# A change to a kernel

A Trainium2 kernel in raw Bass. Each change is traced through the code before it is run; then its result is given, and at the end why.

## The inputs

From the reference program:

~~~python
kernel_name = 'mk_macaron_d1_jaxref_r4_230e6f'
~~~

The reference program's inputs, by name, type and shape:

~~~text
L0_attn_X: float32 [1, 4096, 256]
L0_attn_Wq: float32 [256, 256]
L0_attn_Wk: float32 [256, 256]
L0_attn_Wv: float32 [256, 256]
L0_attn_Wo: float32 [256, 256]
L0_attn_We: float32 [32, 256]
L0_ffn_w_gate: float32 [704, 256]
L0_ffn_w_up: float32 [704, 256]
L0_ffn_w_down: float32 [256, 704]
~~~

## The kernel

This version passes the check below. Parts that the changes do not touch are left out, as marked.

~~~python
from contextlib import ExitStack, contextmanager
import numpy as np
import concourse.bass as bass
from concourse import mybir
F32 = mybir.dt.float32
F32R = mybir.dt.float32r
I32 = mybir.dt.int32
ALU = mybir.AluOpType
ACT = mybir.ActivationFunctionType
AX = mybir.AxisListType
P = 128
T = 4096
# ... lines 13 to 15 left out
H = 16
DK = D // H
DE = D // 8
I = 704
# ... lines 20 to 23 left out
QB = 512
NQB = T // QB
KT = T // P
QT = QB // P
KB = T // 512
STEPS = H * NQB
# ... lines 30 to 32 left out
class Chain:
    def __init__(self, eng, sem):
        self.eng, self.sem, self.base, self.n = eng, sem, 0, 0
# ... lines 36 to 38 left out
    def settle(self):
        if not is_first(self.base) or self.n:
            self.eng.wait_ge(self.sem, self.base + self.n)
# ... lines 42 to 55 left out
def in_pairs(eng, count, body):
    for b in range(2):
        body(b, b % 2)
    with eng.Fori(2, count - 2, 2) as b:
# ... lines 60 to 63 left out
def has_next(b):
    return not isinstance(b, int) or b + 1 < NQB
# ... lines 66 to 75 left out
def weights_phase(nc, sem, weights, ident, x_all, x_in, stats, out_w):
    wg, wu, wd, wq, wk, wv, wo, we = weights
    with ExitStack() as ctx:
        sb = lambda name, shape, dt=F32: ctx.enter_context(nc.sbuf_tensor(name, shape, dt))
# ... lines 80 to 82 left out
        raw = [sb(f"raw{m}", [P, width]) for m, width in enumerate(WIDTH)]
        xn = [sb(f"w_xn{m}", [P, width]) for m, width in enumerate(WIDTH)]
        step_sb = [sb(f"w_step{m}", [P, width]) for m, width in enumerate(WIDTH)]
        scale_sb = [sb(f"w_scale{m}", [P, nb]) for m, nb in enumerate(NB)]
        raw_attn = [sb(f"raw_attn{n}", [P, KD, D]) for n in range(4)]
        raw_e = sb("raw_e", [DE, D])
        around = sb("w_around", [P, 2])
# ... lines 90 to 125 left out
        with nc.Block() as block:
# ... lines 127 to 140 left out
            def _(pool):
# ... lines 142 to 150 left out
                for m in range(2):
                    pool.wait_ge(step_ready, m + 1)
                    pool.tensor_tensor(xn[m][:, :], xn[m][:, :], step[m], ALU.add).then_inc(back_chain, 1)
# ... lines 154 to 158 left out
            def _(dve):
# ... lines 160 to 188 left out
                dve.tensor_tensor(xn[2][:, :], xn[2][:, :], step[2], ALU.add).then_inc(down_chain, 1)
# ... lines 190 to 219 left out
            def _(act):
# ... lines 221 to 223 left out
                def high(u):
                    act.wait_ge(w_turned, u + 1)
                    act.activation(units[u][3], turned(u), ACT.Copy).then_inc(w_hi_ready, 1)
# ... lines 227 to 243 left out
def norm_scales(dve, link, norm, var_ready, root_ready):
    stats, mean, var, tmp, rstd, root = norm
    me, mo = stats[:, :, 1], stats[:, :, 4]
    link(dve.tensor_tensor(mean, me, mo, ALU.add))
# ... lines 248 to 250 left out
    link(dve.tensor_tensor(var, stats[:, :, 2], stats[:, :, 5], ALU.add))
    link(dve.tensor_scalar(var, var, 1.0 / D, EPS, ALU.mult, ALU.add))
    dve.scalar_tensor_tensor(out=var, in0=tmp, scalar=0.25, in1=var, op0=ALU.mult, op1=ALU.add).then_inc(var_ready, 1)
# ... lines 254 to 258 left out
    link(dve.tensor_scalar(tmp, tmp, -0.5, 1.5, ALU.mult, ALU.add))
# ... lines 260 to 262 left out
def ffn_phase(nc, sem, tag, x_all, norm, ident, reload, w, out, saves, x_spill):
    stats, mean, var, tmp, rstd, root = norm
    with ExitStack() as ctx:
        sb = lambda name, shape, dt=F32: ctx.enter_context(nc.sbuf_tensor(name + tag, shape, dt))
# ... lines 267 to 270 left out
        xc, sg = sb("xc", [P, D]), sb("sg", [P, I])
        src, xn, step, dst = [[sb(f"{name}{n}", [P, width]) for n in range(2)] for name, width in [("src", J), ("xn", J), ("step", J), ("dst", JP)]]
        scale = [sb(f"scale{n}", [P, NJ]) for n in range(2)]
        around = sb("around", [P, 2])
        xt_hi, xt_lo = sb("xt_hi", [P, KD, P], F32R), sb("xt_lo", [P, KD, P], F32R)
        ht_hi, ht_lo = [[sb(f"ht_{part}{n}", [P, KI, P], F32R) for n in range(2)] for part in ("hi", "lo")]
# ... lines 277 to 297 left out
        def run(eng, rounds, chains=()):
# ... lines 299 to 301 left out
            with eng.Fori(first, last, 2) as t, ExitStack() as counts:
# ... lines 303 to 312 left out
        with nc.Block() as block:
            @block.sync
            def _(sp):
                if out is not None:
                    ov = out.rearrange("a (t p) d -> (a t) p d", p=P)
                    with sp.Fori(0, TT) as t:
# ... lines 319 to 321 left out
                else:
# ... lines 323 to 325 left out
                    with sp.Fori(0, TT) as t:
# ... lines 327 to 330 left out
            def _(pool):
# ... lines 332 to 336 left out
                def joint_back(t, n):
# ... lines 338 to 340 left out
                    chain(pool.tensor_tensor(xn[n][:, cols], xn[n][:, cols], step[n][:, cols], ALU.add))
# ... lines 342 to 354 left out
            def _(dve):
# ... lines 356 to 375 left out
                def residual(t):
                    dve.wait_ge(dn_ready, t + 1)
                    dve.scalar_tensor_tensor(out=x_all[:, t, :], in0=y_banks[side(t)], scalar=0.5, in1=x_all[:, t, :],
                                             op0=ALU.mult, op1=ALU.add).then_inc(x_done, 1)
# ... lines 380 to 427 left out
                def joint_back(t, n):
                    cols = slice(D, J)
                    dve.wait_ge(step_ready, t + X_LEAD + 1)
                    chain(dve.tensor_tensor(xn[n][:, cols], xn[n][:, cols], step[n][:, cols], ALU.add))
# ... lines 432 to 467 left out
            def _(act):
                act.wait_ge(var_ready, 1)
                act.activation(root, var, ACT.Sqrt).then_inc(root_ready, 1)
                def x_norm(t, n):
# ... lines 472 to 477 left out
                    act.activation(src[n][:, 0:D], xc[:, :], ACT.Copy, scale=rstd[:, bass.ds(t, 1)]).then_inc(xh_ready, 1)
# ... lines 479 to 485 left out
                def x_hi(t):
# ... lines 487 to 489 left out
                    act.activation(xt_hi[:, :, :].rearrange("p a b -> p (a b)"), xt_ps[:, 0:D], ACT.Copy).then_inc(xhi_ready, 1)
# ... lines 491 to 495 left out
                def h_hi(t):
# ... lines 497 to 499 left out
                    act.activation(three(ht_hi[side(t)]), ht_view[side(t)], ACT.Copy).then_inc(hhi_ready, 1)
# ... lines 501 to 594 left out
def projection_phase(nc, sem, x_all, norm, ident, w, v_all, scratch, x_spilled):
    stats, mean, var, tmp, rstd, root = norm
    with ExitStack() as ctx:
        sb = lambda name, shape, dt=F32: ctx.enter_context(nc.sbuf_tensor(name, shape, dt))
        xh = sb("p_xh", [P, QT, D])
        xt_hi, xt_lo = [[sb(f"p_xt_{part}{n}", [P, KD, QB], F32R) for n in range(2)] for part in ("hi", "lo")]
        s_hi, s_lo = [[sb(f"p_s_{part}{n}", [P, 6, QB], F32R) for n in range(2)] for part in ("hi", "lo")]
        xt_ps = ctx.enter_context(nc.psum_tensor("p_xt_ps", [P, KD, QB], F32))
# ... lines 603 to 614 left out
        with nc.Block() as block:
            @block.sync
            def _(sp):
                def body(b, n):
                    cols = slice(b * QB, (b + 1) * QB) if isinstance(b, int) else bass.ds(b * QB, QB)
# ... lines 620 to 631 left out
                in_pairs(sp, NQB, body)
                for n in range(2):
                    sp.wait_ge(saved[n], 16 * SAVES * NQB // 2)
                sp.wait_ge(x_spilled, 16 * TT)
            @block.vector
            def _(dve):
# ... lines 638 to 664 left out
                in_pairs(dve, NQB, body)
            @block.scalar
            def _(act):
                act.wait_ge(var_ready, 1)
                act.activation(root, var, ACT.Sqrt).then_inc(root_ready, 1)
                def x_hi(b, n):
# ... lines 671 to 673 left out
                    act.activation(xt_hi[n][:, :, :], xt_ps[:, :, :], ACT.Copy).then_inc(xhi_ready, 1)
                def body(b, n):
                    if not isinstance(b, int) or b >= 2:
                        act.wait_ge(saved[n], 8 * SAVES * (b - n))
                    for i, (bank, scale, slot) in enumerate(SPLITS):
# ... lines 679 to 683 left out
                        act.activation(s_hi[n][:, slot, :], out_ps[:, bank, :], ACT.Copy, scale=scale).then_inc(hi_ready, 1)
                    for v, bank in enumerate(V_BANKS):
                        act.wait_ge(out_ready, NP * b + len(PROD) + 1 + v)
                        for i in range(2):
                            last = act.activation(v_all[:, :, b * QT + 2 * v + i, :],
                                                  out_ps[:, bank, i * D:(i + 1) * D].rearrange("p (h i) -> p h i", h=H), ACT.Copy)
                        last.then_inc(v_copied, 1)
                x_hi(0, 0)
                in_pairs(act, NQB, body)
            @block.tensor
            def _(pe):
                def turn(b):
                    pe.wait_ge(xh_ready, b + 1)
                    if not is_first(b):
                        pe.wait_ge(xlo_ready, b)
                    for k in range(KD):
                        for j in range(QT):
                            last = pe.transpose(xt_ps[:, k, j * P:(j + 1) * P], xh[:, j, k * P:(k + 1) * P], ident[:, :])
                    last.then_inc(xt_ready, 1)
                def body(b, n):
                    pe.wait_ge(xlo_ready, b + 1)
                    for name, col, bank in PROD:
                        if bank == NEXT_AFTER and has_next(b):
                            turn(b + 1)
                        if not is_first(b):
                            pe.wait_ge(lo_ready, NS * (b - 1) + SPLIT_BY[bank])
                            if bank == V_BANKS[1]:
                                pe.wait_ge(v_copied, 2 * b)
                        cols = slice(col, col + P)
                        for k in range(KD):
                            last = three_products(pe, out_ps[:, bank, :], w[name + "_hi"][:, k, cols], w[name + "_lo"][:, k, cols],
                                                  xt_hi[n][:, k, :], xt_lo[n][:, k, :], k == 0, k == KD - 1)
                        last.then_inc(out_ready, 1)
                    for v, bank in enumerate(V_BANKS):
                        if v == 1:
                            pe.wait_ge(lo_ready, NS * b + SPLIT_BY[bank])
                        for i in range(2):
                            tok = slice((2 * v + i) * P, (2 * v + i + 1) * P)
                            for k in range(KD):
                                last = three_products(pe, out_ps[:, bank, i * D:(i + 1) * D], xt_hi[n][:, k, tok], xt_lo[n][:, k, tok],
                                                      w["v_hi"][:, k, :], w["v_lo"][:, k, :], k == 0, k == KD - 1)
                        last.then_inc(out_ready, 1)
                turn(0)
                in_pairs(pe, NQB, body)
COARSE = 3
RING = 8
GROUP = 4
PAIRS = KT // 2
NG = PAIRS // GROUP
UNITS = QT * KB
AHEAD = 16
WAVES = ["CCfffCfffCffffff", "fffCffffffCfffCC"]
CHUNKS = 3
def group_of_waves():
    waves, tiles, products, ended = [], [0, 0], [0, 0], []
    count = 0
    for k in range(len(WAVES[0])):
        wave = []
        for r in range(2):
            if WAVES[r][k] == "C":
                wave.append((r, None, products[r], count))
                products[r] += 1
                count += 1
            else:
                tile, chunk = divmod(tiles[r], CHUNKS)
                wave.append((r, tile, chunk, None))
                tiles[r] += 1
                if chunk == CHUNKS - 1:
                    ended.append((tile, r))
        waves.append(wave)
    return waves, ended
GROUP_WAVES, TILES_ENDED = group_of_waves()
UNITS_IN_GROUP = len(WAVES[0]) * 2 - 2 * GROUP * CHUNKS
TILES_IN_GROUP = 2 * GROUP
SUMS_AFTER = TILES_IN_GROUP - 1
INVERT_AFTER = 7
HALF = P // 2
M_ROW = 2 * DK
class Sums:
    ROWS = DK + 1
# ... lines 764 to 774 stand in the diff
        sp.wait_ge(self.total_ready, s + 2)
        sp.dma_start(self.few[:, :], self.total[DK:DK + 1, :]).then_inc(self.few_loaded, 16)
    def save_inverse(self, sp, s):
        sp.wait_ge(self.inv_ready, s + 1)
        sp.dma_start(self.inverses[bass.ds(s, 1), :].rearrange("s (p c) -> (s p) c", p=DK), self.few[:, :]).then_inc(self.inv_saved, 16)
    def spread_inverse(self, sp, s):
        sp.wait_ge(self.inv_saved, 16 * (s + 1))
        sp.dma_start(self.wide[:, :], self.inverses[bass.ds(s, 1), :].to_broadcast([DK, QB])).then_inc(self.spread, 16)
    def store(self, sp, head, block, stored):
# ... lines 784 to 796 stand in the diff
    def multiply(self, eng, s):
        eng.wait_ge(self.spread, 16 * (s + 1))
        eng.tensor_tensor(self.wide[:, :], self.total[0:DK, :], self.wide[:, :], ALU.mult).then_inc(self.result_ready, 1)
def attention_phase(nc, sem, v_all, scratch, sums, first_keys, probs, reload):
    with ExitStack() as ctx:
        sb = lambda name, shape, dt=F32: ctx.enter_context(nc.sbuf_tensor(name, shape, dt))
        key_a, key_b = [[first, sb(f"key_{name}1", [P, T // 2], F32R)] for first, name in zip(first_keys, "ab")]
        key_c = sb("key_c", [P, T // 2], F32R)
        query_a, query_b, query_c = [[sb(f"query_{part}{n}", [P, QB], F32R) for n in range(2)] for part in "abc"]
        max_query = [sb(f"max_query{n}", [P, QB], F32R) for n in range(2)]
        vh = [sb(f"vh{n}", [P, KT, 32]) for n in range(2)]
        tops = [sb(f"tops{n}", [P, QT, KB]) for n in range(2)]
        neg_max = [sb(f"neg_max{n}", [P, QT], F32R) for n in range(2)]
        fine = [ctx.enter_context(nc.psum_tensor(f"fine{n}", [P, 2, QB], F32)) for n in range(2)]
        coarse = [ctx.enter_context(nc.psum_tensor(f"coarse{n}", [P, 512], F32)) for n in range(COARSE)]
        o_ps = ctx.enter_context(nc.psum_tensor("o_ps", [P, QB], F32))
        half_rows = lambda r, first, count: slice(r * HALF + first, r * HALF + first + count)
        first_banks = [bank[:, :] for bank in coarse] + [fine[n][:, r, :] for n in range(2) for r in range(2)]
        def every_other(rows, r):
            return rows.rearrange("d (b two c) -> two d b c", two=2, c=P)[r]
        def in_blocks(rows):
            return rows.bitcast(F32).rearrange("d (b c) -> d b c", c=P)
        def where(s):
            if isinstance(s, int):
                return slice(s // NQB * DK, (s // NQB + 1) * DK), slice(s % NQB * QB, (s % NQB + 1) * QB)
            return bass.ds((s // NQB) % H * DK, DK), bass.ds(s % NQB * QB, QB)
        def load_operand_a(eng, n, buffers, s, loaded):
            rows, cols = where(s)
            for r in range(2):
                for i in range(2):
                    eng.dma_start(buffers[n][half_rows(r, i * DK, DK), :].bitcast(F32), scratch["q_hi"][rows, cols]).then_inc(loaded[n], 16)
                eng.dma_start(buffers[n][half_rows(r, DE, DE), :].bitcast(F32), scratch["c_query"][0:DE, cols]).then_inc(loaded[n], 16)
        filled, v_filled = sem("filled"), sem("v_filled")
        c_loaded = [sem(f"c_loaded{n}") for n in range(3)]
        k_loaded, kb_loaded = [[sem(f"{name}_loaded{n}") for n in range(2)] for name in ("k", "kb")]
        q_loaded = [sem(f"q_loaded{n}") for n in range(2)]
        mq_loaded, m_loaded = [[sem(f"{name}_loaded{n}") for n in range(2)] for name in ("mq", "m")]
        v_ready = sem("v_ready")
        fine_ready, probs_ready, pv_done = sem("fine_ready"), sem("probs_ready"), sem("pv_done")
        coarse_ready, tops_ready, neg_ready = sem("coarse_ready"), sem("tops_ready"), sem("neg_ready")
        TILES = 2 * PAIRS
        FINE = len(fine)
        P_LEAD, V_LEAD = UNITS + AHEAD, RING // GROUP
        C_DMAS, K_DMAS, KB_DMAS, Q_DMAS, MQ_DMAS, M_DMAS = 16 * 2, 16 * 4, 16 * 2, 16 * 10, 16 * 6, 16 * 2 * QT
        def steps(body):
            for s in range(STEPS):
                head, block = divmod(s, NQB)
                body(s, s % 2, head % 2, head // 2, NQB - block)
        def within(s):
            return not isinstance(s, int) or s < STEPS
        with nc.Block() as block:
            @block.gpsimd
            def _(pool):
                link = Chain(pool, filled)
                for n in range(2):
                    link(pool.memset(query_b[n][:, :].bitcast(F32), 0.0))
                for n in range(2):
                    link(pool.memset(key_b[n][:, :].bitcast(F32), 0.0))
                    for r in range(2):
                        link(pool.memset(key_b[n][half_rows(r, M_ROW, 1), :].bitcast(F32), 1.0))
                link = Chain(pool, v_filled)
                for n in range(2):
                    link(pool.memset(vh[n][:, :, :], 0.0))
# ... lines 860 to 865 stand in the diff
                    sums.add_quarters(pool, s)
                pool.sem_inc(sums.total_ready, 1)
                load_v(0, 0)
# ... lines 869 to 881 stand in the diff
                def load_keys_b(n, head):
                    for r in range(2):
                        src = scratch["k_hi"][head * DK:(head + 1) * DK, :]
                        sp.dma_start(in_blocks(key_b[n][half_rows(r, 0, DK), :]), every_other(src, r)).then_inc(kb_loaded[n], 16)
                def load_keys_a(n, head):
                    for r in range(2):
                        for i, name in enumerate(("k_hi", "k_lo")):
                            src = scratch[name][head * DK:(head + 1) * DK, :]
                            sp.dma_start(in_blocks(key_a[n][half_rows(r, i * DK, DK), :]), every_other(src, r)).then_inc(k_loaded[n], 16)
                def load_queries(n, s):
                    load_operand_a(sp, n, query_a, s, q_loaded)
                    load_others(n, s)
                def load_others(n, s):
                    rows, cols = where(s)
                    for r in range(2):
                        sp.dma_start(query_c[n][half_rows(r, 0, HALF), :].bitcast(F32), scratch["c_query"][DE:DE + HALF, cols]).then_inc(q_loaded[n], 16)
                        sp.dma_start(query_b[n][half_rows(r, 0, DK), :].bitcast(F32), scratch["q_lo"][rows, cols]).then_inc(q_loaded[n], 16)
                def load_max(s, n):
                    sp.wait_ge(neg_ready, s + 1)
                    with nc.allow_non_contiguous_dma(reason="the maxima lie one to a partition"):
                        for r in range(2):
                            for j in range(QT):
                                sp.dma_start(query_b[n][half_rows(r, M_ROW, 1), j * P:(j + 1) * P].bitcast(F32),
                                             neg_max[n][:, j:j + 1].bitcast(F32)).then_inc(m_loaded[n], 16)
                load_keys_a(0, 0)
                sp.wait_ge(k_loaded[0], K_DMAS)
                sp.wait_ge(c_loaded[0], C_DMAS)
                sp.wait_ge(mq_loaded[0], MQ_DMAS)
                load_operand_a(sp, 1, max_query, 1, mq_loaded)
                sp.wait_ge(filled, 2)
                load_queries(0, 0)
                sp.wait_ge(filled, 5)
                load_keys_b(0, 0)
                load_keys_a(1, 1)
                sp.wait_ge(filled, 8)
                load_keys_b(1, 1)
                sp.wait_ge(coarse_ready, UNITS)
                load_operand_a(sp, 0, max_query, 2, mq_loaded)
                load_max(0, 0)
                def step(s, half, before_last, last):
                    sp.wait_ge(probs_ready, P_LEAD + TILES * s)
                    if within(s + 1):
                        load_operand_a(sp, 1 - half, query_a, s + 1, q_loaded)
                    if before_last is not None:
                        sums.save_inverse(sp, s - 2)
                    if before_last is not None and not is_first(s - 2):
                        sp.wait_ge(sums.stored, 16 * (s - 2))
                    if within(s + 1):
                        load_others(1 - half, s + 1)
                    if before_last is not None:
                        sums.spread_inverse(sp, s - 2)
                        sp.wait_ge(sums.result_ready, s - 1)
                    if last:
                        sums.copy_sum(sp, s - 1)
                    if before_last is not None:
                        head, block = before_last
                        sums.store(sp, head, slice(block * QB, (block + 1) * QB) if isinstance(block, int) else bass.ds(block * QB, QB), sums.stored)
                    if within(s + 1):
                        load_max(s + 1, 1 - half)
                    if within(s + 3):
                        sp.wait_ge(coarse_ready, UNITS * (s + 2))
                        load_operand_a(sp, 1 - half, max_query, s + 3, mq_loaded)
                step(0, 0, None, False)
                step(1, 1, None, True)
                for block in range(2):
                    step(block + 2, block, (0, block), True)
                for head in range(H - 1):
                    with sp.Fori(0 if head else 1, NQB // 2) as i:
                        for half in range(2):
                            block = 2 * i + half
                            step(sp.snap(head * NQB + block + 2), half, (head, block), True)
                    if head + 2 < H:
                        load_keys_a(head % 2, head + 2)
                        load_keys_b(head % 2, head + 2)
                for block in range(NQB - 2):
                    step((H - 1) * NQB + block + 2, block % 2, (H - 1, block), True)
                    if block == 0:
                        sp.wait_ge(v_ready, H)
                    for dst, src, loaded in reload[block]:
                        sp.dma_start(dst, src).then_inc(loaded, 16)
                sums.save_inverse(sp, STEPS - 2)
                sp.wait_ge(sums.stored, 16 * (STEPS - 2))
                sums.spread_inverse(sp, STEPS - 2)
            @block.tensor
            def _(pe):
                def first_scores(idx):
                    for i in (idx, idx + 1):
                        if i >= len(first_banks):
                            pe.wait_ge(tops_ready, i - len(first_banks) + 1)
                    for i in (idx, idx + 1):
                        coarse_product(first_banks[i % len(first_banks)], i // UNITS, 0, i % UNITS // KB, i % 2, i % KB // 2).then_inc(coarse_ready, 1)
                def coarse_product(bank, n, keys, q, r, kb):
                    return pe.matmul(bank, max_query[n][half_rows(r, 0, HALF), q * P:(q + 1) * P],
                                     key_a[keys][half_rows(r, 0, HALF), kb * 512:(kb + 1) * 512], start=True, stop=True)
                def wait_for_bank(t, n, idx):
                    if idx == 0:
                        pe.wait_ge(mq_loaded[n], MQ_DMAS * ((t - n) // 2 + 1))
                    pe.wait_ge(tops_ready, UNITS * t + idx - COARSE + 1)
                def score_chunk(half, kp, i, r, chunk):
                    cols = slice(i * P, (i + 1) * P)
                    keys, query = [(key_a[kp], query_a[half]), (key_c, query_c[half]), (key_b[kp], query_b[half])][chunk]
                    rows = half_rows(r, 0, HALF if chunk < CHUNKS - 1 else M_ROW + 1)
                    return pe.matmul(fine[i % 2][:, r, :], keys[rows, cols], query[rows, :], start=chunk == 0, stop=chunk == CHUNKS - 1)
                def times_v(s, kp, g):
                    pe.wait_ge(probs_ready, P_LEAD + TILES * s + TILES_IN_GROUP * (g + 1))
                    if g == 0:
                        pe.wait_ge(sums.ot_ready, s + 1)
                    for j in range(2 * GROUP):
                        kt, part = 2 * GROUP * g + j, j % 4
                        last = pe.matmul(o_ps[32 * part:32 * (part + 1), :], vh[kp][:, kt, :], probs[:, kt // 2 % RING, kt % 2, :],
                                         start=g == 0 and j < 4, stop=g == NG - 1 and j >= 4)
                    last.then_inc(pv_done, 1)
                pe.sem_inc(pv_done, V_LEAD)
                pe.wait_ge(k_loaded[0], K_DMAS)
                pe.wait_ge(c_loaded[0], C_DMAS)
                pe.wait_ge(mq_loaded[0], MQ_DMAS)
                for idx in range(0, UNITS, 2):
                    first_scores(idx)
                pe.wait_ge(mq_loaded[1], MQ_DMAS)
                for idx in range(UNITS, UNITS + AHEAD, 2):
                    first_scores(idx)
                for n in range(1, 3):
                    pe.wait_ge(c_loaded[n], C_DMAS)
                pe.wait_ge(tops_ready, UNITS + AHEAD)
                def body(s, half, kp, hp, ends):
                    pe.wait_ge(q_loaded[half], Q_DMAS * (s // 2 + 1))
                    pe.wait_ge(v_ready, 2 * hp + kp + 1)
                    if ends == NQB:
                        pe.wait_ge(kb_loaded[kp], KB_DMAS * (hp + 1))
                    for g in range(NG):
                        unit = AHEAD + UNITS_IN_GROUP * g
                        t, n, keys = (s + 1, 1 - half, 1 - kp if ends == 1 else kp) if unit < UNITS else (s + 2, half, 1 - kp if ends <= 2 else kp)
                        if unit == UNITS and ends == 2 and within(t):
                            pe.wait_ge(k_loaded[1 - kp], K_DMAS * (hp + 1 + kp))
                        for wave in GROUP_WAVES:
                            for r, tile, what, order in wave:
                                if tile is None and within(t):
                                    wait_for_bank(t, n, unit % UNITS + order)
                                elif tile is not None and what == 0:
                                    pe.wait_ge(probs_ready, P_LEAD + TILES * s + TILES_IN_GROUP * g + TILES_ENDED.index((tile, r)) + 1 - 2 * FINE)
                                elif tile is not None and what == CHUNKS - 1 and g == 0 and tile == 0:
                                    pe.wait_ge(m_loaded[half], M_DMAS // 2 * (s - half) + M_DMAS)
                            for r, tile, what, order in wave:
                                if tile is None and within(t):
                                    coarse_product(coarse[(UNITS * t + unit % UNITS + order) % COARSE][:, :], n, keys, unit % UNITS // KB, r, what).then_inc(coarse_ready, 1)
                                elif tile is not None:
                                    last = score_chunk(half, kp, GROUP * g + tile, r, what)
                                    if what == CHUNKS - 1:
                                        last.then_inc(fine_ready, 1)
                        if g > 0:
                            times_v(s, kp, g - 1)
                        elif s > 0:
                            times_v(s - 1, (s - 1) // NQB % 2, NG - 1)
                steps(body)
                times_v(STEPS - 1, 1, NG - 1)
            @block.scalar
            def _(act):
# ... lines 1039 to 1047 stand in the diff
                load_positions(key_a[0], DE, 0, DE, c_loaded[0])
                load_operand_a(act, 0, max_query, 0, mq_loaded)
                act.wait_ge(c_loaded[0], C_DMAS)
                act.wait_ge(mq_loaded[0], MQ_DMAS)
                act.wait_ge(k_loaded[0], K_DMAS)
                load_positions(key_c, 0, DE, HALF, c_loaded[1])
                load_positions(key_a[1], DE, 0, DE, c_loaded[2])
                act.sem_inc(probs_ready, P_LEAD)
                act.sem_inc(sums.ot_ready, 1)
                def body(s, half, kp, hp, ends):
                    for g in range(NG):
                        act.wait_ge(pv_done, NG * s + g + 1)
                        for e, (tile, r) in enumerate(TILES_ENDED):
                            i = GROUP * g + tile
                            act.wait_ge(fine_ready, TILES * s + TILES_IN_GROUP * g + e + 1)
                            act.activation(probs[:, i % RING, r, :], fine[i % 2][:, r, :], ACT.Exp).then_inc(probs_ready, 1)
                            if g == 0 and e == SUMS_AFTER and s > 0:
                                take_sums(s - 1)
                steps(body)
                take_sums(STEPS - 1)
            @block.vector
            def _(dve):
                def reduce_max(t, n, idx, bank):
                    dve.wait_ge(coarse_ready, UNITS * t + idx + 1)
                    dve.tensor_reduce(tops[n][:, idx // KB, idx % KB:idx % KB + 1], bank, AX.X, ALU.max).then_inc(tops_ready, 1)
                def first_max(i):
                    reduce_max(i // UNITS, i // UNITS, i % UNITS, first_banks[i % len(first_banks)])
                def max_rows(t, n):
                    dve.wait_ge(tops_ready, UNITS * (t + 1))
                    if not isinstance(t, int) or t >= 2:
                        dve.wait_ge(m_loaded[n], M_DMAS // 2 * (t - n))
                    dve.tensor_reduce(neg_max[n][:, :], tops[n][:, :, :], AX.X, ALU.max, negate=True).then_inc(neg_ready, 1)
                for i in range(UNITS + 1):
                    first_max(i)
                max_rows(0, 0)
                for i in range(UNITS + 1, UNITS + AHEAD):
                    first_max(i)
                def reduce(t, idx):
                    if within(t):
                        reduce_max(t, t % 2, idx, coarse[(UNITS * t + idx) % COARSE][:, :])
# ... lines 1088 to 1097 stand in the diff
                    for idx in range(INVERT_AFTER + 1, AHEAD):
                        reduce(s + 2, idx)
                steps(body)
def output_phase(nc, sem, x_all, norm, w, reload, x_reload, sums, more):
    stats, at = norm[0], sums.at
    with ExitStack() as ctx:
        sb = lambda name, shape, dt=F32: ctx.enter_context(nc.sbuf_tensor(name, shape, dt))
        at_hi, at_lo = [[sb(f"o_{part}{n}", [P, KD, QB], F32R) for n in range(2)] for part in ("at_hi", "at_lo")]
        y_ps = [ctx.enter_context(nc.psum_tensor(f"o_y_ps{n}", [P, QT, D], F32)) for n in range(2)]
        ahi_ready, alo_ready, y_ready, x_done, stats_done = sem("o_ahi_ready"), sem("o_alo_ready"), sem("o_y_ready"), sem("o_x_done"), sem("o_stats_done")
        LAST = STEPS - 1
        def tokens(b):
            return slice(b * QB, (b + 1) * QB) if isinstance(b, int) else bass.ds(b * QB, QB)
        with nc.Block() as block:
            @block.sync
            def _(sp):
                sp.wait_ge(sums.result_ready, LAST)
                sums.store(sp, H - 1, tokens(NQB - 2), sums.late_stored)
                for dst, src, loaded in more:
                    sp.dma_start(dst, src).then_inc(loaded, 16)
                sums.copy_sum(sp, LAST)
                sums.save_inverse(sp, LAST)
                sp.wait_ge(sums.late_stored, 16)
                sums.spread_inverse(sp, LAST)
                sp.wait_ge(sums.result_ready, LAST + 1)
                sums.store(sp, H - 1, tokens(NQB - 1), sums.late_stored)
            @block.scalar
            def _(act):
                def high(b, n):
                    if isinstance(b, int) and b == 0:
                        act.wait_ge(sums.stored, 16 * (LAST - 1))
                    if isinstance(b, int) and b >= NQB - 2:
                        act.wait_ge(sums.late_stored, 16 * (b + 3 - NQB))
                    if not isinstance(b, int) or b >= 2:
                        act.wait_ge(y_ready, b - 1)
                    act.activation(at_hi[n][:, :, :], at[:, :, tokens(b)], ACT.Copy).then_inc(ahi_ready, 1)
                in_pairs(act, NQB, high)
            @block.gpsimd
            def _(pool):
                def low(b, n):
                    pool.wait_ge(ahi_ready, b + 1)
                    if not isinstance(b, int) or b >= 2:
                        pool.wait_ge(y_ready, b - 1)
                    pool.tensor_tensor(at_lo[n][:, :, :], at[:, :, tokens(b)], at_hi[n][:, :, :].bitcast(F32), ALU.subtract).then_inc(alo_ready, 1)
                in_pairs(pool, NQB, low)
            @block.tensor
            def _(pe):
                pe.wait_ge(*reload)
                def body(b, n):
                    pe.wait_ge(alo_ready, b + 1)
                    if not isinstance(b, int) or b >= 2:
                        pe.wait_ge(x_done, b - 1)
                    for j in range(QT):
                        tok = slice(j * P, (j + 1) * P)
                        for k in range(KD):
                            last = three_products(pe, y_ps[n][:, j, :], at_hi[n][:, k, tok], at_lo[n][:, k, tok], w["o_hi"][:, k, :], w["o_lo"][:, k, :],
                                                  k == 0, k == KD - 1)
                    last.then_inc(y_ready, 1)
                in_pairs(pe, NQB, body)
            @block.vector
            def _(dve):
                def statistics(b):
                    dve.wait_ge(x_done, b + 1)
                    for j in range(QT):
                        dve.bn_stats(stats[:, b * QT + j, :], x_all[:, b * QT + j, :]).then_inc(stats_done, 1)
                def body(b, n):
                    dve.wait_ge(y_ready, b + 1)
                    xb = x_all[:, b * QT:(b + 1) * QT, :] if isinstance(b, int) else x_all[:, bass.ds(b * QT, QT), :]
                    dve.tensor_tensor(xb, y_ps[n][:, :, :], xb, ALU.add).then_inc(x_done, 1)
                    if is_first(b):
                        sums.invert(dve, LAST)
                    else:
                        statistics(b - 1)
                    if isinstance(b, int) and b == 1:
                        sums.multiply(dve, LAST)
                sums.add_halves(dve, LAST)
                sums.add_quarters(dve, LAST)
                dve.wait_ge(*x_reload)
                in_pairs(dve, NQB, body)
                statistics(NQB - 1)
                dve.wait_ge(stats_done, TT)
def macaron_kernel(nc, x, wq, wk, wv, wo, we, w_gate, w_up, w_down, out):
    with ExitStack() as ctx:
        sem = lambda name: ctx.enter_context(nc.semaphore(name))
        def sbufs(stack, shapes):
            return {name: stack.enter_context(nc.sbuf_tensor(name, shape, dt)) for name, (shape, dt) in shapes.items()}
# ... lines 1184 to 1187 left out
        scratch = {name: nc.dram_tensor("scratch_" + name, [rows, T], F32, kind="Internal").ap()
                   for name, rows in [("q_hi", D), ("q_lo", D), ("k_hi", D), ("k_lo", D), ("c_key", 3 * DE), ("c_query", 3 * DE)]} | {"inv_sums": nc.dram_tensor("scratch_inv_sums", [STEPS, QB], F32, kind="Internal").ap()}
# ... lines 1190 to 1196 left out
        v_all = ctx.enter_context(nc.sbuf_tensor("v_all", [P, H, TT, DK], F32))
# ... lines 1198 to 1205 left out
        sums = Sums(nc, ctx, sem, scratch["inv_sums"])
# ... lines 1207 to 1214 left out
        probs = x_all[:, :, :].rearrange("p t d -> p (t d)").rearrange("p (i r q) -> p i r q", r=2, q=QB)
# ... lines 1216 to 1237 left out
~~~

## The check

Each version is built for the chip and then run in the instruction-level simulator with its race detector on. The run must end, and the outputs must be finite and agree with the reference within bounds. A version can fail by a data race, a semaphore race, a deadlock, NaN or inf, wrong values, a read of memory that it has not written, or a refusal by the build. The simulator fills memory that was never written with NaN and refuses most reads of bytes that still belong to an earlier tile.

## Change 1, to the kernel above

~~~diff
--- before.py
+++ after.py
@@ -764,11 +764,11 @@
     def __init__(self, nc, ctx, sem, inverses):
         sb = lambda name, shape: ctx.enter_context(nc.sbuf_tensor(name, shape, F32))
         self.at = sb("at", [P, KD, T])
-        self.ot, self.quarter = [sb(f"ot{n}", [32 + self.ROWS, QB]) for n in range(2)], sb("quarter", [self.ROWS, QB])
+        self.ot, self.half, self.quarter = sb("ot", [3 * 32 + self.ROWS, QB]), sb("half", [32 + self.ROWS, QB]), sb("quarter", [self.ROWS, QB])
         self.total = sb("total", [self.ROWS, QB])
         self.few, self.wide = sb("few", [DK, QB // DK]), sb("wide", [DK, QB])
         self.inverses = inverses
-        self.ot_ready, self.half_ready, self.quarter_ready, self.total_ready = sem("ot_ready"), sem("half_ready"), sem("quarter_ready"), sem("total_ready")
+        self.ot_ready, self.moved, self.half_ready, self.quarter_ready, self.total_ready = sem("ot_ready"), sem("ot_moved"), sem("half_ready"), sem("quarter_ready"), sem("total_ready")
         self.few_loaded, self.inv_ready, self.inv_saved = sem("few_loaded"), sem("inv_ready"), sem("inv_saved")
         self.spread, self.result_ready, self.stored, self.late_stored = sem("spread"), sem("result_ready"), sem("stored"), sem("late_stored")
     def copy_sum(self, sp, s):
@@ -784,13 +784,16 @@
         first = head * DK % P
         sp.dma_start(self.at[first:first + DK, head * DK // P, block], self.wide[:, :]).then_inc(stored, 16)
     def add_halves(self, eng, s):
+        upper = 32 + self.ROWS
         eng.wait_ge(self.ot_ready, s + 2)
-        eng.tensor_tensor(self.ot[0][:, :], self.ot[0][:, :], self.ot[1][:, :], ALU.add).then_inc(self.half_ready, 1)
+        eng.tensor_copy(self.half[:, :], self.ot[2 * 32:2 * 32 + upper, :]).then_inc(self.moved, 1)
+        eng.wait_ge(self.moved, s + 1)
+        eng.tensor_tensor(self.ot[0:upper, :], self.ot[0:upper, :], self.half[:, :], ALU.add).then_inc(self.half_ready, 1)
         eng.wait_ge(self.half_ready, s + 1)
     def add_quarters(self, eng, s):
-        eng.tensor_copy(self.quarter[:, :], self.ot[0][32:32 + self.ROWS, :]).then_inc(self.quarter_ready, 1)
+        eng.tensor_copy(self.quarter[:, :], self.ot[32:32 + self.ROWS, :]).then_inc(self.quarter_ready, 1)
         eng.wait_ge(self.quarter_ready, s + 1)
-        eng.tensor_tensor(self.total[:, :], self.ot[0][0:self.ROWS, :], self.quarter[:, :], ALU.add).then_inc(self.total_ready, 1)
+        eng.tensor_tensor(self.total[:, :], self.ot[0:self.ROWS, :], self.quarter[:, :], ALU.add).then_inc(self.total_ready, 1)
     def invert(self, eng, s):
         eng.wait_ge(self.few_loaded, 16 * (s + 1))
         eng.reciprocal(self.few[:, :], self.few[:, :]).then_inc(self.inv_ready, 1)
@@ -860,6 +863,7 @@
                     link(pool.memset(vh[n][:, :, DK:DK + 1], 1.0))
                 def load_v(n, head):
                     pool.tensor_copy(vh[n][:, :, 0:DK], v_all[:, head, :, :]).then_inc(v_ready, 1)
+                    pool.wait_ge(v_ready, head + 1)
                 def combine(s):
                     sums.add_halves(pool, s)
                     sums.multiply(pool, s - 1)
@@ -869,13 +873,11 @@
                 load_v(1, 1)
                 sums.add_halves(pool, 0)
                 sums.add_quarters(pool, 0)
-                with pool.Fori(0, H // 2 - 1) as hp:
-                    for n in range(2):
-                        with pool.Fori(1, NQB + 1) as i:
-                            combine((2 * hp + n) * NQB + i)
-                        load_v(n, 2 * hp + n + 2)
-                with pool.Fori((H - 2) * NQB + 1, STEPS - 1) as s:
+                for s in range(1, STEPS - 1):
                     combine(s)
+                    head, block = divmod(s, NQB)
+                    if block == 0 and head + 1 < H:
+                        load_v((head + 1) % 2, head + 1)
                 sums.multiply(pool, STEPS - 2)
             @block.sync
             def _(sp):
@@ -1039,9 +1041,7 @@
                 def take_sums(s):
                     act.wait_ge(pv_done, V_LEAD + NG * (s + 1))
                     act.wait_ge(sums.total_ready, s + 1)
-                    for half in range(2):
-                        last = act.activation(sums.ot[half][:, :], o_ps[2 * 32 * half:2 * 32 * half + 32 + sums.ROWS, :], ACT.Copy)
-                    last.then_inc(sums.ot_ready, 1)
+                    act.activation(sums.ot[:, :], o_ps[0:3 * 32 + sums.ROWS, :], ACT.Copy).then_inc(sums.ot_ready, 1)
                 def load_positions(buffer, first, row, count, loaded):
                     for r in range(2):
                         act.dma_start(in_blocks(buffer[half_rows(r, first, count), :]), every_other(scratch["c_key"][row:row + count, :], r)).then_inc(loaded, 16)
@@ -1088,10 +1088,9 @@
                 def body(s, half, kp, hp, ends):
                     for idx in range(AHEAD, UNITS):
                         reduce(s + 1, idx)
-                    reduce(s + 2, 0)
                     if within(s + 1):
                         max_rows(s + 1, 1 - half)
-                    for idx in range(1, INVERT_AFTER + 1):
+                    for idx in range(0, INVERT_AFTER + 1):
                         reduce(s + 2, idx)
                     if s > 0:
                         sums.invert(dve, s - 1)
~~~

### Trace

1. The hunks, in order.
 - Hunk 1: two `ot` tensors become one `ot` of `[3 * 32 + ROWS, QB]` plus `half` of `[32 + ROWS, QB]`, and semaphore `moved` ("ot_moved") is added.
 - Hunk 2: `add_halves` copies `ot[64:...]` to `half`, waits on `moved`, then adds into `ot[0:upper]`. `add_quarters` is renamed to the single `ot`.
 - Hunk 3: `load_v` waits on `v_ready` for its own copy.
 - Hunk 4: the Pool's three hardware loops become one unrolled Python loop over `combine`, with `load_v` inside.
 - Hunk 5: `take_sums` uses one activation from `o_ps` to `ot`.
 - Hunk 6: on the Vector queue, `reduce(s + 2, 0)` moves from before `max_rows(s + 1)` to after it.

2. Sizes. `out_ps[:, bank, i * D:(i + 1) * D]` for i in 0..1, next to 512-column banks, and DE = 2·DK in `half_rows(r, DE, DE)` agree with D = 256, DK = 16, DE = 32. So ROWS = 17 and upper = 49. `ot` is [113, 512], `half` [49, 512], `quarter` [17, 512]. Before: 2 + 1 tensors of 2048 bytes per partition. After: 1 + 1 + 1 of the same. Space does not grow. One semaphore is added against the 256 on the core, of which some are reserved; the total of the others cannot be formed from the printed lines.

3. Operand legality. `ot[2 * 32:2 * 32 + upper, :]` is partitions 64..112, starting on a quadrant boundary and ending below 128. It is copied to partitions 0..48. The Pool reads SBUF only; `o_ps` is read by ScalarE alone. `ot[0:49]` and `half[0:49]` both start at partition 0, so the Vector call for LAST has two SBUF inputs in one quadrant, outside the hang condition in the Trainium skill's VectorE page. The same holds for `ot[0:17]` and `quarter`.

4. Does the single activation read unwritten PSUM? It now includes rows 49..63, which the old two did not read beyond row 48 of each half. `times_v` writes `o_ps[32 * part:32 * (part + 1), :]` from `vh[kp][:, kt, :]`, 32 columns wide, for part 0..3. Columns 17..31 of `vh` hold the `memset(..., 0.0)`. All 128 rows of `o_ps` are written, and the extra rows are zeros. Each quadrant still gets its own `start` at j < 4 of g = 0. One bank, 512 fp32 columns: legal. Closed.

5. Values. Old: ot0 = rows 0..48, ot1 = rows 64..112, sum, then rows 32..48 onto 0..16. New: `half` = rows 64..112, `ot[0:49] += half`, then rows 32..48 onto 0..16. The association is the same: (q0+q2)+(q1+q3).

6. Does the new copy race on the Pool? The Trainium skill's GPSIMD page says consecutive Pool instructions are no barrier between cores. The copy reads partitions owned by cores 4..7 and writes those of cores 0..3, so the in-place add needs a wait. `eng.wait_ge(self.moved, s + 1)` follows: s = 0 gives 1 increment and waits for 1; s = 1 gives 2 and waits for 2; s = 126 gives 127 and waits for 127. On DVE, LAST = 127 gives 128 and waits for 128. Only one incrementer is in flight at a time. The add is followed by `wait_ge(self.half_ready, s + 1)` before the quarter copy. Closed.

7. Can step s+1's copy overwrite `half` while the add of s still reads it? The `half_ready` wait in the same call closes that.

8. Can ScalarE overwrite `ot` too early? `take_sums(s)` waits `total_ready >= s + 1`. The seed gives 1 and `add_quarters(s - 1)` raises it to s + 1. That last add was issued after waits on `moved`, `half_ready` and `quarter_ready`, so all `ot` reads of s - 1 are finished, partitions 64..112 included. In the other direction `ot_ready` has seed 1 plus one per `take_sums`, so `s + 2` means activation s completed. The increment now sits on the only activation. PE's `wait_ge(sums.ot_ready, s + 1)` before refilling `o_ps` likewise covers the whole read. Closed.

9. `quarter` and `total` across steps: the copy into `quarter` for s follows `ot_ready >= s + 2`, which ScalarE gave after `total_ready >= s + 1`; the previous reader of `quarter` is done. `multiply(s - 1)` reads `total` written by add s - 1, ordered by the same chain. The write of `total` at s comes after `multiply(s - 1)`: the quarter copy is issued after that multiply, and the wait on `quarter_ready` before the write covers both. SP's row read in `copy_sum(s - 1)` finished before `few_loaded`, hence before the inverse and `spread`, which `multiply` waits on.

10. The unrolled loop. With T = 4096, NQB = 8 and STEPS = 128. Old: combine 1..8, then load_v(0, 2); combine 9..16, load_v(1, 3); ...; hp = 6, n = 1: combine 105..112, load_v(1, 15); then combine 113..126. New: s = 8 gives head 1, block 0, load_v(0, 2); s = 16 gives load_v(1, 3); s = 112 gives head 14, load_v(1, 15); s = 120 gives head + 1 = 16, skipped; the last s is 126. The sequences are identical, and `sums.multiply(pool, STEPS - 2)` follows.

11. Is `vh[0]` free at s = 8? `combine(8)` waits `ot_ready >= 10`, so the products of step 8 are complete, and head 0 used `vh[0]` only through step 7. Could the new `v_ready` wait hang? load_v(0, 0) raises it to 1 and waits 1; load_v(1, 15) raises it to 16 and waits 16. The Pool is the only incrementer and its copy depends on nothing later. PE at step 16 waits 2·1 + 0 + 1 = 3, met after combine(8). The wait adds only latency. SP's `wait_ge(v_ready, H)` still reaches 16.

12. The Vector reorder. UNITS = 4·8 = 32; UNITS_IN_GROUP = 32 - 24 = 8; NG = 4. Body s: reduces for t = s+1, idx 16..31, then `max_rows(s + 1)` waiting `tops_ready >= 32(s + 2)`. At s = 0 the start gave 48, idx 16..31 bring 64, and the wait is 64: exactly met without unit (2, 0). At s = 126 the count is 4096 and the wait is 32·128 = 4096. At s = 127 it is skipped. The removed filler is not needed for the count.

13. Does the postponed reduce close a cycle with PE? `max_rows` needs `m_loaded[n] >= 64·(t - n)`, meaning load_max through t - 2 = s - 1. PE already waited for that load in body s - 1, before issuing unit (s + 1, 16), which DVE has consumed. PE at unit (s + 2, 2) waits `tops_ready >= 32(s + 2)`, which is met, and unit 3 waits for one more, given by reduce(s + 2, 0), which only needs its own product. No cycle.

14. Coverage: old idx 0, then 1..7, invert, 8..15; new 0..7, invert, 8..15. Same set and bank rotation. reduce(s + 2, 0) writes `tops[s % 2]` while `max_rows(s + 1)` reads the other one. The last reader of `tops[s % 2]` is `max_rows(s)`, one body earlier, and the `tops_ready` wait in `max_rows(s + 1)` counts reduces issued after it, so it is complete. The invert's place relative to units 7 and 8 is unchanged, so SP and Pool see the same chain.

15. LAST runs on DVE in the next block. `half` is written there before it is read, `ot` came from `take_sums(127)`, and `ot_ready` reaches 129 = LAST + 2. Whether a left-out line still names `sums.ot[n]` cannot be seen; all printed uses are converted.

16. Weighing: no fault found. The riskiest new access is the Pool's add reading `half`, written by other cores, and `eng.wait_ge(self.moved, s + 1)` closes it. The overwrite of the merged `ot` is closed by `total_ready`. The forecast is a pass.

Verdict before the run: it passes the check (chance of passing: 93 in 100).

### Result

The version passed the check. It also gave the right result on a Trainium2 chip.

## Why change 1 passed

A near version failed with a data race:

~~~text
RaceCondition: Serialization hazard (Pool instruction with Q7 core 4 reading SBUF partitions 64-79 then Pool instruction with Q7 core 0 reading SBUF partitions 64-79): the earlier instruction is Pool instruction #141 and engine Pool is only synchronized with Pool instructions through #140 when the current instruction issues; two Q7 cores both reading, or both writing, the same 16 SBUF partitions at the same time can corrupt data and hang the Pool engine (seen on trn2 hardware). Make the Pool engine wait for the earlier instruction's completion before it issues the current one.
Earlier instruction:
[cut]
~~~

From that version to this one:

~~~diff
--- before.py
+++ after.py
@@ -864,4 +864,5 @@
                 def load_v(n, head):
                     pool.tensor_copy(vh[n][:, :, 0:DK], v_all[:, head, :, :]).then_inc(v_ready, 1)
+                    pool.wait_ge(v_ready, head + 1)
                 def combine(s):
                     sums.add_halves(pool, s)
~~~

The most fragile place is where `load_v` meets the new first Pool read of `add_halves`. `load_v` copies `vh[n][:, :, 0:DK]` from `v_all` over all 128 partitions, so core 4 reads 64-79. The next Pool compute instruction after a `load_v` that precedes `add_halves` now starts at partition 64: `self.ot[2 * 32:2 * 32 + upper, :]`. Cores are counted from the operand's start partition (a settled fact), so core 0 reads 64-79. Two cores may then read the same 16 partitions at once.

`pool.wait_ge(v_ready, head + 1)` makes Pool wait until that copy has completed. `ot_ready >= s + 2` cannot replace it, because ScalarE's increment says nothing about the `v_all` copy.

The near version differs only in lacking that line. Its message names core 4, then core 0, both reading 64-79, with Pool synchronized only through #140 while the earlier instruction is #141. The pair is a `load_v` copy and the `half` copy: among the Pool instructions of the attention phase only `load_v` has core 4 reading 64-79, and the wait that removes the message stands right after it. The rule comes from the message.

In the kernel before the change, the first Pool operands of `add_halves` started at partition 0, like `load_v`, so each core kept its own partitions. The later copy from 32 came after the `half_ready` wait.

The trace in hindsight. The forecast was right, but the risk that the near version hit was not closed by its real cause. Step 6 says "The copy reads partitions owned by cores 4..7 and writes those of cores 0..3": the operand starts at 64, so cores 0..3 read 64..112 and write 0..48, and the following add reads `half` on the same cores. Step 11 says "The wait adds only latency": it prevents core 4 and core 0 from reading 64-79 together. Step 16 repeats step 6's error in "reading `half`, written by other cores". The counts in steps 8, 10, 12 and 13 recount correctly. The pass settles the doubt of step 15 about left-out uses of `sums.ot[n]`, and step 2's open semaphore total.

To carry over. When a Pool instruction gets an operand with a new start partition, map cores from each operand's start and compare with the Pool instruction before it; where two different cores touch the same 16 partitions, look for a wait on the earlier instruction's completion.
